# A change to a kernel

A Trainium2 kernel in raw Bass. Each change is traced through the code before it is run; then its result is given, and at the end why.

## The inputs

From the reference program:

~~~python
kernel_name = 'mk_decoder_postln_d1_seqx_r8_54f13d'
~~~

The reference program's inputs, by name, type and shape:

~~~text
x: float32 [32, 56, 128]
ctx_1024: float32 [32, 1500, 128]
L0_attn_W_in: float32 [128, 128]
L0_attn_b_in: float32 [128]
L0_attn_W_qkva: float32 [2048, 128]
L0_attn_b_qkva: float32 [2048]
L0_attn_W_y: float32 [128, 512]
L0_attn_b_y: float32 [128]
L0_attn_W_out: float32 [128, 128]
L0_attn_b_out: float32 [128]
L0_attn_h0_re: float32 [8, 32, 32]
L0_attn_h0_im: float32 [8, 32, 32]
L0_xattn_Wq: float32 [128, 128]
L0_xattn_Wk: float32 [128, 128]
L0_xattn_Wv: float32 [128, 128]
L0_xattn_Wo: float32 [128, 128]
L0_ffn_attn_mask: bool [512, 512]
L0_ffn_Wg: float32 [128, 16]
L0_ffn_Wq: float32 [16, 128, 64]
L0_ffn_bq: float32 [16, 64]
L0_ffn_Wkv: float32 [16, 128, 128]
L0_ffn_bkv: float32 [16, 128]
L0_ffn_Wo: float32 [16, 64, 128]
L0_ffn_bo: float32 [128]
L0_ffn_ln_g: float32 [128]
L0_ffn_ln_b: float32 [128]
~~~

## The kernel

This version passes the check below. Parts that the changes do not touch are left out, as marked.

~~~python
from contextlib import ExitStack
import numpy as np
import concourse.bass as bass
from concourse import mybir
F32 = mybir.dt.float32
F32R = mybir.dt.float32r
ACT = mybir.ActivationFunctionType
ALU = mybir.AluOpType
AX = mybir.AxisListType
BATCH, TIME, DM = 32, 56, 128
HEADS, DH = 8, 32
PAIRS = HEADS // 2
TP = 64
GB = 4
GROUPS = BATCH // GB
PB = PAIRS * GB
GT = GB * TIME
# ... lines 18 to 33 left out
def spread(ap, axis, count):
    ap = ap.unsqueeze(axis)
    shape = list(ap.shape)
    shape[axis] = count
    return ap.broadcast_to(shape)
class Chain:
    def __init__(self, eng, sem, base):
        self.eng, self.sem, self.base, self.n = eng, sem, base, 0
# ... lines 42 to 46 left out
FILLS = [(0, "VB", 0), (0, "VB", 1), (1, "VB", 2), (1, "VB", 3), (1, "Z", 0), (2, "QB", 0), (2, "QB", 1),
         (3, "QB", 2), (3, "QB", 3), (3, "U", 0), (4, "VA", 0), (4, "VA", 1), (5, "VA", 2), (5, "VA", 3),
         (5, "A", 0), (5, "A", 1), (6, "QA", 0), (6, "QA", 1), (6, "O", 0), (6, "O", 1), (7, "QA", 2), (7, "QA", 3)]
RING = {(kind, k): i % 2 for i, (_, kind, k) in enumerate(FILLS)}
# ... lines 51 to 57 stand in the diff
    HALF = PAIRS // 2
    HB = HALF * GB
    LAST = GROUPS - 1
    with ExitStack() as ctx:
        def sb(name, shape):
            return ctx.enter_context(nc.sbuf_tensor("m_" + name, shape, F32))
        def sem(name):
            return ctx.enter_context(nc.semaphore("m_" + name))
# ... lines 66 to 70 left out
        bcol = sb("bcol", [128, 2])
        wv, bv = sb("wv", [128, 512]), sb("bv", [128, 512])
# ... lines 73 to 76 left out
        uT = sb("uT", [128, GB, TP])
        uS = sb("uS", [128, GB, SLOTS, 32])
        ag = sb("ag", [128, 2, 8, TP])
        mag, root = sb("mag", [128, 8 * TP]), sb("root", [128, 8 * TP])
        qk = sb("qk", [128, 4, PAIRS, GB, TP])
# ... lines 82 to 87 left out
        gd = sb("gd", [128, 3, PAIRS, GB, TP])
# ... lines 89 to 95 left out
        v1 = sb("v1", [128, GB * 2, 512])
        sm = sb("sm", [128, 2, 2, GB, 2, TP])
        ysb = sb("ysb", [128, PAIRS, GB, 2, TIME])
        z2 = sb("z2", [128, GT])
# ... lines 100 to 103 left out
        s_x, s_ident, s_front, s_load = sem("x_loaded"), sem("ident_loaded"), sem("front_loaded"), sem("rest_loaded")
# ... lines 105 to 107 left out
        s_pfill, s_pevac = sem("fills_for_act"), sem("fills_read_by_act")
        s_vfill, s_vevac = sem("fills_for_dve"), sem("fills_read_by_dve")
        s_silu, s_us = sem("silu_ready"), sem("slot_u_ready")
        s_sq, s_mag, s_root, s_inv, s_rho = sem("squares"), sem("mag2_ready"), sem("root_ready"), sem("inv_ready"), sem("rho_ready")
        s_pp, s_gates = sem("phases_ready"), sem("gates_ready")
# ... lines 113 to 118 stand in the diff
        s_dve, s_pool = sem("dve_chain"), sem("pool_chain")
        s_bout = sem("bout_added")
        s_pads, s_h0pad, s_signs, s_h0sign = sem("pads_set"), sem("h0_zeroed"), sem("signs_set"), sem("h0_signed")
        s_stats = sem("stats_ready")
        s_ln, s_root1, s_x1 = sem("ln_chain"), sem("rstd_root"), sem("x1_ready")
# ... lines 124 to 129 stand in the diff
            ahead = {"VB": 0, "QB": 1, "VA": 1, "U": 2, "A": 2, "QA": 2}[kind]
# ... lines 131 to 138 stand in the diff
            for _, other, j in FILLS:
                if (other, j) == (kind, k):
                    return fills_before(g, dve) + n
                n += (other in TO_DVE) == dve and has(other, g)
        def ahead_index(kind, g, k):
            dve = kind in TO_DVE
            return sum((other in TO_DVE) == dve for other, _, _ in AHEAD[:AHEAD.index((kind, g, k))])
        def silu_index(g, kind):
# ... lines 147 to 160 stand in the diff
            x_v = io["x"].rearrange("(j two) t d -> (two t) j d", two=2)
            sp.dma_start(x1[:, 0:4, :], x_v[:, 0:4, :]).then_inc(s_x0, 16)
            sp.dma_start(win[:], io["w_inT"]).then_inc(s_front, 16)
            sp.dma_start(bcol[:], io["b_col"]).then_inc(s_front, 16)
            sp.dma_start(wgate[:], io["w_gate"]).then_inc(s_front, 16)
            sp.dma_start(bgate[:], io["b_gate"]).then_inc(s_front, 16)
            sp.dma_start(wqk[:], io["w_qk"]).then_inc(s_load, 16)
            sp.dma_start(bqk[:], io["b_qk"]).then_inc(s_load, 16)
            sp.dma_start(wv[:], io["w_v"]).then_inc(s_load, 16)
            sp.dma_start(bv[:], io["b_v"].partition_broadcast(128)).then_inc(s_load, 16)
            sp.dma_start(mask[:], io["mask"]).then_inc(s_load, 16)
# ... lines 172 to 178 left out
            def spread_gates(j, half):
                for hh in range(2):
                    for odd in range(2):
                        for r in range(2):
                            rows = slice(64 * hh + 32 * r, 64 * hh + 32 * r + 32)
                            sp.dma_start(gd[rows, :, 2 * half + odd, :, :].rearrange("p g b t -> p g (b t)"),
                                         gx[64 * hh + 32 * odd:64 * hh + 32 * odd + 32, :, GB * half:GB * half + GB, :].rearrange(
                                             "p g b t -> p g (b t)")).then_inc(s_exp[half], 16)
            def spread_group(j):
                sp.wait_ge(s_gates, j + 1)
                sp.wait_ge(s_rho, j + 1)
                for half in range(2):
                    sp.wait_ge(s_h0, 2 * j + half - 1) if not (isinstance(j, int) and j == 0) else None
# ... lines 192 to 196 left out
        def _(pe):
            held = {0: None, 1: None}
            def fill(kind, g, k, index, bank):
                if held[bank] is not None:
                    pe.wait_ge(*held[bank])
                out = pb[bank]
                if kind == "U":
                    pe.matmul(out[:, 0:GT], win[:], xT[:, bass.ds(g * GT, GT)], start=True, stop=True).then_inc(s_pfill, 1)
                if kind == "A":
                    for c in range(2):
                        m = pe.matmul(out[:, c * GT:(c + 1) * GT], wgate[:, k, c, :], uT[:, :, 0:TIME], start=(c == 0), stop=(c == 1),
                                      skip_group_check=True)
                    m.then_inc(s_pfill, 1)
                if kind in ("QA", "QB"):
                    for c in range(2):
                        m = pe.matmul(out[:, c * GT:(c + 1) * GT], wqk[:, k, 2 * (kind == "QB") + c, :], uT[:, :, 0:TIME],
                                      start=(c == 0), stop=(c == 1), skip_group_check=True)
                    m.then_inc(s_pfill, 1)
                if kind in ("VA", "VB"):
                    cols = slice(256 * (kind == "VB"), 256 * (kind == "VB") + 256)
# ... lines 217 to 223 stand in the diff
                                      start=(i == 0), stop=(i == 2 * PAIRS - 1))
                    m.then_inc(s_pfill, 1)
                if kind == "O":
                    pe.matmul(out[0:ROWS, 0:DM], z2[:, k * ROWS:(k + 1) * ROWS], wout[:], start=True, stop=True).then_inc(s_vfill, 1)
                held[bank] = (s_vevac, index + 1) if kind in TO_DVE else (s_pevac, 2 * index + 2)
            def scores(step):
                pair, tile = step // 2, step % 2
                for b in range(GB):
                    pbi = pair * GB + b
                    for hh in range(2):
                        rows = slice(64 * hh, 64 * hh + 64)
                        bank = pb[2 + hh][:, :].rearrange("p (b v t) -> p b v t", b=GB, v=2)
                        for q in range(4):
                            slot, prt = 4 * tile + q, slice(32 * q, 32 * q + 32)
                            if slot < 6:
                                h = HALVES[slot]
                                out = bank[prt, b, :, :].rearrange("p v (n two h) -> p v n two h", two=2, h=h)[:, :, :, 1, :]
                                lhs = kl[rows, slot, pbi, :] if h > 1 else kv[rows, pbi, 0:TP:2]
                                rhs = ql[rows, slot, :, pbi, :].rearrange("p v (n h) -> p v n h", h=h)
                            else:
                                d = slice(32 * (slot - 6), 32 * (slot - 6) + 32)
                                out, lhs, rhs = bank[prt, b, :, d], kv[rows, pbi, d], qv[rows, :, pbi, d]
                            m = pe.matmul(out, lhs, rhs, start=True, stop=True, skip_group_check=True)
                m.then_inc(s_S, 1)
            def mix(g, step):
                pair, tile = step // 2, step % 2
                pe.wait_ge(s_mask, 8 * g + step + 2)
                for b in range(GB):
                    for hh in range(2):
                        u = 2 * pair + hh
                        m = pe.matmul(pb[4 + pair][64 * hh:64 * hh + 64, b * 2 * TIME:(b + 1) * 2 * TIME].rearrange("p (v t) -> p v t", v=2),
                                      v1[:, 2 * b + tile, 64 * u:64 * u + 64], sm[:, step % 2, hh, b, :, 0:TIME],
                                      start=False, stop=True, skip_group_check=True)
                m.then_inc(s_Y, 1)
            def initial(g, half):
                pe.wait_ge(s_lev, 2 * g + half + 1)
                pe.wait_ge(s_klev, 2 * g + half + 1)
                if not isfirst(g):
                    pe.wait_ge(s_yev, 4 * g - 2 + 2 * half)
                for pair in range(HALF * half, HALF * half + HALF):
                    m = pe.matmul(pb[4 + pair][:, 0:2 * GT].rearrange("p (b v t) -> p b v t", b=GB, v=2)[:, :, 0, :], h0[:, pair, :],
                                  qf[:, pair, :, 0:TIME], start=True, stop=True, skip_group_check=True)
                m.then_inc(s_h0, 1)
            def body(g):
                initial(g, 0)
# ... lines 269 to 278 stand in the diff
                    if step + 1 < 8:
                        scores(step + 1)
                    for at, kind, k in FILLS:
                        if at != step or not has(kind, g):
                            continue
                        if kind == "Z":
                            pe.wait_ge(s_yev, 4 * g)
                        if (kind, k) == ("VA", 0):
                            pe.wait_ge(s_us, 8 * g + 16)
                        if (kind, k) == ("A", 0):
                            pe.wait_ge(s_silu, silu_index(g, "U") + 1)
                        if (kind, k) == ("O", 0):
                            pe.wait_ge(s_silu, silu_index(g, "Z") + 1)
                        fill(kind, g + 2 if kind == "U" else g, k, fill_index(g, kind, k), RING[kind, k])
            pe.wait_ge(s_ident, 16)
            pe.wait_ge(s_x0, 16)
            for j in range(TILES):
# ... lines 296 to 300 left out
                if j == 3:
                    pe.wait_ge(s_front, 64)
                    pe.wait_ge(s_xt, 1)
                    fill("U", 0, 0, 0, 0)
            pe.wait_ge(s_silu, 1)
            pe.wait_ge(s_xt, 4)
            for i, (kind, g, k) in enumerate(AHEAD):
                if i == 0:
                    continue
                if (kind, g, k) == ("QA", 0, 0):
                    pe.wait_ge(s_signs, 4)
                if (kind, k) == ("VA", 0):
                    pe.wait_ge(s_load, 144)
                    pe.wait_ge(s_us, 8)
                if (kind, g, k) == ("A", 1, 0):
                    pe.wait_ge(s_silu, 2)
                fill(kind, g, k, ahead_index(kind, g, k), i % 2)
            pe.wait_ge(s_h0sign, 2)
            body(0)
            with pe.Fori(1, GROUPS - 2) as g:
                for i, k in ((0, 2), (1, 3)):
                    held[i] = (s_pevac, 2 * fills_before(g, False) - 2 + 2 * i)
                body(g)
            for i in range(2):
                held[i] = (s_pevac, 2 * fills_before(GROUPS - 2, False) - 2 + 2 * i)
# ... lines 326 to 335 stand in the diff
                t = pe.transpose(pb[4 + j // 4][:, (j % 4) * ROWS:(j % 4 + 1) * ROWS], x1[:, j, :], ident[0:ROWS, 0:ROWS])
                if j % 4 == 3:
                    t.then_inc(s_x1T_ps, 1)
        @block.scalar
        def _(act):
# ... lines 341 to 343 left out
            act.dma_start(bout[:], io["b_out"].partition_broadcast(128)).then_inc(s_load, 16)
            act.dma_start(wout[:], io["w_outT"]).then_inc(s_load, 16)
            act.dma_start(wy[:], io["w_yT"]).then_inc(s_load, 16)
            act.dma_start(keep["hmask"][:], io["hmask"]).then_inc(s_load, 16)
            def silu(idx, count, bank, bias):
                act.wait_ge(s_pfill, count + 1)
                if not (isinstance(idx, int) and idx == 0):
                    act.wait_ge(s_silu, idx)
                act.activation(silu_a[:], bank[:, 0:GT], ACT.Sigmoid, bias=bias).then_inc(s_pevac, 1)
                act.activation(silu_b[:], bank[:, 0:GT], ACT.Identity, bias=bias).then_inc(s_pevac, 1)
            def read(kind, g, k, index, bank):
# ... lines 355 to 361 stand in the diff
                        pair = HALF * (kind == "QB") + c
                        i = act.activation(qk[:, k, pair, :, 0:TIME], src, ACT.Identity,
                                           bias=bqk[:, 4 * k + pair:4 * k + pair + 1])
                    i.then_inc(s_pevac, 1)
            def slot_tokens(g, idx):
                act.wait_ge(s_silu, idx + 1)
                for slot in range(SLOTS):
# ... lines 369 to 374 left out
                    act.activation(dst, src, ACT.Copy).then_inc(s_us, 1)
            def squares(g, gates_read):
                act.wait_ge(s_pevac, gates_read)
                for r in range(2):
                    act.activation(sq[:, r, :], ag[:, r, :, :].rearrange("p c t -> p (c t)"), ACT.Square).then_inc(s_sq, 1)
            def roots(g):
                act.wait_ge(s_mag, g + 1)
                act.activation(root[:], mag[:], ACT.Sqrt).then_inc(s_root, 1)
            def y_out(g, pair):
# ... lines 384 to 394 stand in the diff
                    for k in range(4):
                        read("QB", g + 1, k, fill_index(g, "QB", k), RING["QB", k])
# ... lines 397 to 402 stand in the diff
                    for k in range(2):
                        read("A", g + 2, k, fill_index(g, "A", k), RING["A", k])
                    act.wait_ge(s_gates, g + 2)
                    act.wait_ge(s_rho, g + 2)
                    squares(g + 2, 2 * fill_index(g, "A", 1) + 2)
# ... lines 408 to 410 left out
                    for k in range(4):
                        read("QA", g + 2, k, fill_index(g, "QA", k), RING["QA", k])
                y_out(g, 3)
            for i, (kind, g, k) in enumerate(AHEAD):
                index = ahead_index(kind, g, k)
                if kind == "U":
                    act.wait_ge(s_front, 64)
                    silu(g, index, pb[i % 2], bcol[:, 0:1])
# ... lines 419 to 425 stand in the diff
                        act.wait_ge(s_pp, 1)
                    if (kind, g, k) == ("QA", 1, 0):
                        act.wait_ge(s_qv, 1)
                        act.wait_ge(s_kv, 1)
                    read(kind, g, k, index, i % 2)
                if (kind, k) == ("A", 1):
                    act.wait_ge(s_gates, g) if g else None
                    act.wait_ge(s_rho, g) if g else None
                    squares(g, 2 * index + 2)
                    roots(g)
            body(0)
            with act.Fori(1, GROUPS - 2) as g:
# ... lines 438 to 444 stand in the diff
        def _(pool):
            pool.memset(uT[:], 0.0).then_inc(s_pads, 1)
# ... lines 447 to 449 left out
            def silu(count, out):
                pool.wait_ge(s_pevac, 2 * count + 2)
                pool.tensor_tensor(out, silu_a[:].rearrange("p (b t) -> p b t", b=GB),
                                   silu_b[:].rearrange("p (b t) -> p b t", b=GB), ALU.mult).then_inc(s_silu, 1)
            def half_of(a, half):
                return a[:, HALF * half:HALF * half + HALF].rearrange("p a b t -> p (a b t)")
            def rho(g, base):
                c = Chain(pool, s_pool, base)
                pool.wait_ge(s_inv, g + 1)
                if not isfirst(g):
# ... lines 460 to 465 left out
            def turn_k(g, half, base):
# ... lines 467 to 469 left out
                pool.wait_ge(s_pevac, qk_read(g, half))
# ... lines 471 to 474 left out
                if not isfirst(g):
                    pool.wait_ge(s_S, 8 * g - 4 + 4 * half)
                pool.tensor_tensor(kv[:, HB * half:HB * half + HB].rearrange("p c t -> p (c t)"), ka, kb, ALU.add).then_inc(s_kv, 1)
                return c.n
            def levels_k(g, half, base):
# ... lines 480 to 483 left out
                for h in HALVES[::-1][1:]:
                    slot = HALVES.index(h)
# ... lines 486 to 493 left out
                    else:
                        c.step(pool.tensor_tensor(ko, ks, sv[:, :, 0, :], ALU.mult))
                        c.wait()
                        total = rk[:].rearrange("p (n two h) -> p n two h", two=2, h=h)[:, :, 1, h - 1]
                        c.step(pool.tensor_tensor(sv[:, :, 0, :], sv[:, :, 0, :], spread(total, 2, h), ALU.mult))
# ... lines 499 to 504 stand in the diff
                w = wqk[:, kind].rearrange("p a (hh r d) -> p a hh r d", hh=2, r=2)[:, :, :, 1, :]
                pool.tensor_scalar(w, w, -1.0, None, ALU.mult).then_inc(s_signs, 1)
# ... lines 507 to 509 left out
            h0im = h0[:].rearrange("p a (hh r e) -> p a hh r e", hh=2, r=2)[:, :, :, 1, :]
            pool.tensor_scalar(h0im, h0im, sign, None, ALU.mult).then_inc(s_h0sign, 1)
            pool.tensor_scalar(wy[:, 1, :, :], wy[:, 1, :, :], sign, None, ALU.mult).then_inc(s_h0sign, 1)
# ... lines 513 to 518 stand in the diff
            n += rho(1, n)
            pool.wait_ge(s_load, 16 * 9)
            pool.wait_ge(s_xt_ps, 4)
            pool.tensor_tensor(x1[:], x1[:], spread(bout[0:ROWS, :], 1, TILES), ALU.add).then_inc(s_bout, 1)
            START, STEPS = n, 2 * (2 + 12) + 1
            def body(g):
# ... lines 525 to 532 stand in the diff
                    pool.wait_ge(s_us, 8 * g + 16)
                    silu(fill_index(g, "U", 0), uT[:, :, 0:TIME])
# ... lines 535 to 540 stand in the diff
            with pool.Fori(1, GROUPS - 2) as g:
# ... lines 542 to 549 stand in the diff
            def cmul_split(c, t, out0, out1):
                c.step(dve.tensor_tensor(out0, t[0][0], t[1][1], ALU.subtract))
                c.step(dve.tensor_tensor(out1, t[0][1], t[1][0], ALU.add))
            def squares(g):
                dve.wait_ge(s_sq, 2 * g + 2)
                if not isfirst(g):
                    dve.wait_ge(s_rho, g)
                dve.tensor_tensor(mag[:], sq[:, 0, :], sq[:, 1, :], ALU.add).then_inc(s_mag, 1)
            def gates_1(c, g):
                dve.wait_ge(s_root, g + 1)
                c.step(dve.tensor_scalar(den[:], mag[:], 1.0, None, ALU.add))
                c.wait()
                c.step(dve.tensor_tensor(inv[:], root[:], den[:], ALU.mult))
                c.wait()
                c.step(dve.reciprocal(third[:], inv[:]))
                c.wait()
                dve.tensor_tensor(inv[:], third[:], den[:], ALU.mult).then_inc(s_inv, 1)
                dve.wait_ge(s_inv, g + 1)
                t = tmp[:, 1, 0:8 * TP]
                c.step(dve.tensor_tensor(t, inv[:], inv[:], ALU.mult))
                c.wait()
                c.step(dve.tensor_tensor(t, t, mag[:], ALU.mult))
                c.wait()
                c.step(dve.tensor_scalar(t, t, -0.5, 1.5, ALU.mult, ALU.add))
                c.wait()
                c.step(dve.tensor_tensor(inv[:], inv[:], t, ALU.mult))
                c.wait()
                dve.tensor_tensor(pp[:].rearrange("p r c t -> p r (c t)"), ag[:].rearrange("p r c t -> p r (c t)"),
                                  spread(inv[:], 1, 2), ALU.mult).then_inc(s_pp, 1)
            def eighths(t):
                return t.rearrange("p r c (n j) -> p r (c n) j", j=8)
            def gates_2(c, g):
                run, one = eighths(gx[:, 1:3]), eighths(pp[:])
                dve.wait_ge(s_pp, g + 1)
                if not isfirst(g):
# ... lines 585 to 589 left out
                for j in range(1, 8):
                    c.step(dve.tensor_tensor(ta, run[:, :, :, j - 1], spread(one[:, 0, :, j], 1, 2), ALU.mult))
                    c.step(dve.tensor_tensor(tb, run[:, :, :, j - 1], spread(one[:, 1, :, j], 1, 2), ALU.mult))
# ... lines 593 to 595 left out
            def gates_3(c, g):
# ... lines 597 to 601 left out
                for n in range(1, 8):
                    c.step(dve.tensor_tensor(ta, bp[:, :, :, n - 1], spread(run[:, 0, :, n - 1, 7], 1, 2), ALU.mult))
                    c.step(dve.tensor_tensor(tb, bp[:, :, :, n - 1], spread(run[:, 1, :, n - 1, 7], 1, 2), ALU.mult))
# ... lines 605 to 610 stand in the diff
                for r in range(2):
                    c.step(dve.tensor_tensor(ta[:, r], run[:, r], spread(b[:, 0], 2, 8), ALU.mult))
                    c.step(dve.tensor_tensor(tb[:, r], run[:, r], spread(b[:, 1], 2, 8), ALU.mult))
# ... lines 614 to 616 left out
                dve.tensor_tensor(run[:, 1], ta[:, 1], tb[:, 0], ALU.add).then_inc(s_gates, 1)
            def turn_q(c, g, half):
                k = 2 * g + half
                dve.wait_ge(s_exp[half], 128 * g + 128)
                if not (isfirst(g) and half == 0):
                    dve.wait_ge(s_klev, k)
                pre = gd[:, 0, HALF * half:HALF * half + HALF].rearrange("p a b t -> p (a b t)")
                two = suf[:].rearrange("p (n two) -> p n two", two=2)
                dve.tensor_copy(rk[:], pre).then_inc(s_rk, 1)
# ... lines 626 to 632 stand in the diff
                out = qv[:, :, HB * half:HB * half + HB].rearrange("p v c t -> p v (c t)")
                c.step(dve.tensor_tensor(ta, q, spread(cr, 1, 2), ALU.mult))
                c.step(dve.tensor_tensor(tb, q, spread(ci, 1, 2), ALU.mult))
                c.wait()
                if not isfirst(g):
                    dve.wait_ge(s_S, 8 * g - 4 + 4 * half)
                dve.tensor_tensor(out[:, 0], ta[:, 0], tb[:, 1], ALU.subtract).then_inc(s_turn, 1)
                dve.tensor_tensor(out[:, 1], ta[:, 1], tb[:, 0], ALU.add).then_inc(s_qv, 1)
            def levels(c, g, half, sizes):
                pre = gd[:, 0, HALF * half:HALF * half + HALF].rearrange("p a b t -> p (a b t)")
                if sizes[0] == 1:
                    dve.wait_ge(s_rk, 3 * (2 * g + half) + 3)
                    dve.wait_ge(s_turn, 2 * g + half + 1)
                    dve.wait_ge(s_qv, 2 * g + half + 1)
                for h in sizes:
                    slot = HALVES.index(h)
                    pv = pre.rearrange("p (n two h) -> p n two h", two=2, h=h)
                    for v in range(2):
                        qs = qv[:, v, HB * half:HB * half + HB].rearrange("p c (n two h) -> p (c n) two h", two=2, h=h)[:, :, 1, :]
                        qo = ql[:, slot, v, HB * half:HB * half + HB].rearrange("p c (n h) -> p (c n) h", h=h)
                        c.step(dve.tensor_tensor(qo, qs, pv[:, :, 1, :], ALU.mult))
                    c.wait()
                    c.step(dve.tensor_tensor(pv[:, :, 1, :], pv[:, :, 1, :], spread(pv[:, :, 0, h - 1], 2, h), ALU.mult))
# ... lines 656 to 666 stand in the diff
                    dve.wait_ge(s_Y, 8 * g + step - 1)
                dve.tensor_tensor(sm[:, step % 2].rearrange("p u b v t -> p (u b v) t"),
# ... lines 669 to 674 stand in the diff
                    dve.wait_ge(s_vfill, index + tl + 1)
                    dve.tensor_tensor(tokens, pb[banks[tl]][0:ROWS, 0:DM], tokens, ALU.add).then_inc(s_vevac, 1)
                    dve.wait_ge(s_vevac, index + tl + 1)
                    dve.bn_stats(stats[:, row, :].rearrange("p a d -> p (a d)"), tokens).then_inc(s_stats, 1)
# ... lines 679 to 681 left out
            c = Chain(dve, s_dve, 0)
            squares(0)
# ... lines 684 to 736 stand in the diff
            STEPS = body(0, START)
            with dve.Fori(1, GROUPS - 2) as g:
                body(g, START + STEPS * g)
# ... lines 740 to 746 stand in the diff
            dve.wait_ge(s_ln, TILES)
            dve.tensor_scalar(rstd[:], mv[:, :, 1], EPS, None, ALU.add).then_inc(s_ln, 1)
# ... lines 749 to 756 left out
def cross(nc, io, keep, late, psum, pb):
# ... lines 758 to 761 left out
    with ExitStack() as ctx:
        def sb(name, shape, dt=F32):
            return ctx.enter_context(nc.sbuf_tensor("x_" + name, shape, dt))
        def sem(name):
            return ctx.enter_context(nc.semaphore("x_" + name))
# ... lines 767 to 795 left out
        def _(sp):
            for dst, src in ((wq, "xq3"), (wk, "xk"), (wvx, "xv"), (wo, "xo")):
                sp.dma_start(dst[:], io[src]).then_inc(s_w, 16)
            def context(m, par):
                sp.dma_start(raw[par][:], io["ctx"][m].rearrange("(p k) d -> p k d", k=KT_N) if isinstance(m, int) else
                             io["ctx"][bass.ds(m, 1)].rearrange("a (p k) d -> p (a k) d", k=KT_N)).then_inc(s_ctx[par], 16)
            def stack(par):
                for part, half in enumerate((khi, khi, klo)):
                    for q in range(QN):
                        sp.dma_start(k3[par][32 * part:32 * part + 32, q, :].bitcast(F32), half[par][32 * q:32 * q + 32, :].bitcast(F32)).then_inc(s_k3[par], 16)
# ... lines 806 to 814 left out
                sp.dma_start(dst, src).then_inc(late["sem"], 16)
# ... lines 816 to 830 left out
            sp.wait_ge(late["sem"], 16 * len(late["loads"]))
        @block.tensor
        def _(pe):
# ... lines 834 to 842 left out
            def transposes(m, par, c, f):
                if c == 0:
                    pe.wait_ge(s_ctx[par], 16 * (m // 2 + 1) if isinstance(m, int) else 8 * (m - par) + 16)
# ... lines 846 to 863 left out
            def piece(n, par, k, f, has_v, has_tk):
                if k < 3 and has_v:
                    vals(1 - par, k, f)
                elif k >= 3 and has_tk:
# ... lines 868 to 899 left out
            def batch(n, par, first, has_v, has_tk):
# ... lines 901 to 903 left out
                for k in range(KT_N):
# ... lines 905 to 913 left out
                    if k == 2 and par == 0 and not first:
                        out_proj((n - 1) // 2 if isinstance(n, int) else pair_of[0] - 1)
                    if k >= 1:
                        if k == 1:
                            pe.wait_ge(s_read, 2 + (sfill(n) - 6 if not (isinstance(n, int) and n == 0) else 9))
# ... lines 919 to 931 left out
        def _(act):
            act.sem_inc(s_act, 2)
            for f in range(16):
                q, c = f // 4, f % 4
                act.wait_ge(s_qf, f + 1)
                act.activation(qr[:, q, c * 4 * ROWS:(c + 1) * 4 * ROWS], pb[f % 4][0:96, 0:4 * ROWS], ACT.Copy).then_inc(s_qhi, 1)
            def k_hi(par, c, f, bank):
                act.wait_ge(s_stage, f + 1)
                act.activation(khi[par][:, c * CH:(c + 1) * CH], bank[:, 0:CH], ACT.Copy).then_inc(s_khi, 1)
# ... lines 941 to 963 left out
        def _(dve):
# ... lines 965 to 974 left out
            def blocks(n, par):
                src = qr[:, :, bass.ds(n * TIME, TIME)].bitcast(F32)
                dve.tensor_tensor(qbd[par][:], spread(src, 2, HQ),
                                  keep["hmask"][0:96, 0:HQ].unsqueeze(1).unsqueeze(3).broadcast_to([96, QN, HQ, TIME]), ALU.mult).then_inc(s_qbd, 1)
            def t_read(par, c, f, bank):
                dve.wait_ge(s_stage, f + 1)
                dve.tensor_copy(ctxT[par][:, c * CH:(c + 1) * CH], bank[:, 0:CH]).then_inc(s_read, 1)
            def k_lo(par, c, f, bank, khis):
                dve.wait_ge(s_khi, khis)
                dve.tensor_tensor(klo[par][:, c * CH:(c + 1) * CH], bank[:, 0:CH],
                                  khi[par][:, c * CH:(c + 1) * CH].bitcast(F32), ALU.subtract).then_inc(s_read, 1)
            def v_read(par, c, f, bank):
                dve.wait_ge(s_stage, f + 1)
                dve.tensor_copy(vx[par][:, 4 * c:4 * c + 4, :], bank[0:KP, :].rearrange("p (t d) -> p t d", t=4)).then_inc(s_read, 1)
            def tk(m, par, f, p):
                for k, what in enumerate(("T0", "T1", "K0", "T2", "K1", "K2")):
                    c, bank = int(what[1]), bank_stage[(p + k) % 2]
                    if what[0] == "T":
                        t_read(par, c, f + k, bank)
                    else:
                        k_lo(par, c, f + k, bank, 3 * m + c + 1)
# ... lines 996 to 1014 left out
            def residual(i):
                row = bass.ds(i, 1)
                dve.wait_ge(s_out, i + 1)
                dve.tensor_tensor(x1[:, row, :].rearrange("p a d -> p (a d)"), pb[7][0:ROWS, 0:DM],
                                  x1[:, row, :].rearrange("p a d -> p (a d)"), ALU.add).then_inc(s_res, 1)
                dve.wait_ge(s_res, i + 1)
                dve.bn_stats(stats[:, row, :].rearrange("p a d -> p (a d)"), x1[:, row, :].rearrange("p a d -> p (a d)")).then_inc(s_stats, 1)
            def pair(i, last):
                batch(2 * i, 0, True, not last, i)
                if not (isinstance(i, int) and i == 0):
                    residual(i - 1)
# ... lines 1026 to 1030 left out
            residual(TILES - 1)
# ... lines 1032 to 1035 left out
            dve.tensor_scalar(rstd[:], mv[:, :, 1], EPS, None, ALU.add).then_inc(s_ln, 1)
# ... lines 1037 to 1041 left out
def experts(nc, io, keep, late, psum, pb):
# ... lines 1043 to 1045 left out
    with ExitStack() as ctx:
        def sb(name, shape, dt=F32):
            return ctx.enter_context(nc.sbuf_tensor("e_" + name, shape, dt))
        def sem(name):
            return ctx.enter_context(nc.semaphore("e_" + name))
# ... lines 1051 to 1082 left out
        s_y_ps, s_var, s_root, s_res, s_outn, s_fin = (sem(n) for n in ("scattered", "variance", "root", "residual", "out_normed", "out_stored"))
# ... lines 1084 to 1181 left out
        def _(dve):
# ... lines 1183 to 1191 left out
            dve.tensor_tensor(lg[:], L, spread(red[:], 2, EX), ALU.subtract).then_inc(s_sub, 1)
            dve.wait_ge(s_exp, 1)
            c.step(dve.tensor_reduce(red[:], lg[:], AX.X, ALU.add))
# ... lines 1195 to 1198 left out
            for h in range(CAP):
                dve.tensor_tensor(pr[:, 0:KL, h, :], lg[:], spread(red[:], 2, EX), ALU.mult).then_inc(s_pr, 1)
            iota = spread(w["iota"][:], 1, 16)
# ... lines 1202 to 1204 left out
            for rnd, idx in enumerate((i1, i2)):
                c.step(dve.tensor_reduce(m1[:], sc[:], AX.X, ALU.max))
                c.wait()
                c.step(dve.tensor_tensor(t1[:], sc[:], spread(m1[:], 2, BATCH), ALU.is_equal))
# ... lines 1209 to 1213 left out
                if rnd == 0:
                    c.step(dve.tensor_tensor(t1[:], iota, spread(idx[:], 2, BATCH), ALU.is_equal))
                    c.wait()
                    c.step(dve.scalar_tensor_tensor(sc[:], t1[:], -4.0, sc[:], ALU.mult, ALU.add))
# ... lines 1218 to 1227 left out
            dve.tensor_tensor(oh[:], iota, spread(i1[:], 2, BATCH), ALU.is_equal).then_inc(s_oh, 1)
# ... lines 1229 to 1234 left out
            for e in range(EX):
                dve.wait_ge(s_qkv_ps, e + 1)
                dve.tensor_tensor(qkv[:, e, :, :], pb[4 + e % 4][0:TIME, 0:CAP * 192].rearrange("l (c x) -> l c x", c=CAP),
                                  spread(w["bqkv"][:, e, :], 1, CAP), ALU.add).then_inc(s_qkv, 1)
            dve.wait_ge(s_qkv, EX)
            for i in range(CAP):
                for j in range(CAP):
                    c.step(dve.tensor_tensor(ta[:], qkv[:, :, i, 0:EDH], qkv[:, :, j, EDH:2 * EDH], ALU.mult))
                    c.wait()
                    dve.tensor_reduce(att[:, :, i, j], ta[:], AX.X, ALU.add).then_inc(s_att, 1)
# ... lines 1245 to 1256 left out
            for i in range(CAP):
# ... lines 1258 to 1260 left out
                dve.tensor_tensor(av[:, i, :, :], ta[:], tb[:], ALU.add).then_inc(s_av, 1)
# ... lines 1262 to 1265 left out
            for f in range(8):
# ... lines 1267 to 1269 left out
                dve.tensor_tensor(ao[:, c0:c0 + 7:2, :], pb[4 + f % 4][0:TIME, :].rearrange("l (s d) -> l s d", s=4),
                                  spread(w["bo"][0:TIME, :], 1, 4), ALU.add).then_inc(s_ao, 1)
# ... lines 1272 to 1275 left out
            for r in range(2):
# ... lines 1277 to 1283 left out
                dve.tensor_scalar(rstd[:], mv[:, :, 1], EPS, None, ALU.add).then_inc(s_var, 1)
# ... lines 1285 to 1304 left out
        psum = ctx.enter_context(nc.psum_tensor("psum", [128, 8 * 512], F32))
        pb = [psum[:, 512 * i:512 * i + 512] for i in range(8)]
# ... lines 1307 to 1377 left out
~~~

## The check

Each version is built for the chip and then run in the instruction-level simulator with its race detector on. The run must end, and the outputs must be finite and agree with the reference within bounds. A version can fail by a data race, a semaphore race, a deadlock, NaN or inf, wrong values, a read of memory that it has not written, or a refusal by the build. The simulator fills memory that was never written with NaN and refuses most reads of bytes that still belong to an earlier tile.

## Change 1, to the kernel above

~~~diff
--- before.py
+++ after.py
@@ -51,7 +51,7 @@
 AHEAD = [("U", 0, 0), ("A", 0, 0), ("A", 0, 1), ("QA", 0, 0), ("QA", 0, 1), ("QA", 0, 2), ("QA", 0, 3),
          ("QB", 0, 0), ("QB", 0, 1), ("QB", 0, 2), ("QB", 0, 3), ("VA", 0, 0), ("VA", 0, 1), ("VA", 0, 2), ("VA", 0, 3),
          ("U", 1, 0), ("A", 1, 0), ("A", 1, 1), ("QA", 1, 0), ("QA", 1, 1), ("QA", 1, 2), ("QA", 1, 3)]
-TO_DVE = ("VA", "VB", "O")
+TO_DVE = ("O",)
 def mixer(nc, io, keep, psum, pb):
     x1, xT = keep["x1"], keep["xT"]
     ident = keep["ident"]
@@ -113,6 +113,7 @@
         s_exp = [sem("gates_spread0"), sem("gates_spread1")]
         s_rk = sem("rho_for_pool")
         s_turn = sem("q_turned_first")
+        s_v = sem("v_ready")
         s_qv, s_kv, s_lev, s_klev = sem("q_turned"), sem("k_turned"), sem("q_levels"), sem("k_levels")
         s_S, s_mask, s_Y, s_yev = sem("scores_filled"), sem("scores_masked"), sem("y_step_done"), sem("y_read")
         s_h0 = sem("h0_added")
@@ -124,6 +125,8 @@
         s_x1T_ps, s_x1T = sem("x1T_in_psum"), sem("x1T_ready")
         def isfirst(g):
             return isinstance(g, int) and g == 0
+        def isfinal(g):
+            return isinstance(g, int) and g == LAST
         def has(kind, g):
             if kind in ("Z", "O"):
                 return not isfirst(g)
@@ -131,8 +134,8 @@
             return not (isinstance(g, int) and g + ahead > LAST)
         def fills_before(g, dve):
             if dve:
-                return 4 if isfirst(g) else 2 + 10 * g
-            return 18 if isfirst(g) else 17 + 12 * g if not (isinstance(g, int) and g == LAST) else 17 + 12 * (g - 1) + 5
+                return 0 if isfirst(g) else 2 * g - 2
+            return len(AHEAD) if isfirst(g) else 21 + 20 * g if not isfinal(g) else 21 + 20 * (g - 1) + 13
         def fill_index(g, kind, k):
             dve = kind in TO_DVE
             n = 0
@@ -147,14 +150,12 @@
             if isinstance(g, int) and g == LAST:
                 return 14
             return 1 + 2 * g if kind == "Z" else 2 + 2 * g
-        def isfinal(g):
-            return isinstance(g, int) and g == LAST
         def qk_read(g, half):
             if isinstance(g, int) and (g == 0 or (g == 1 and half == 0)):
                 return 2 * ahead_index("QB" if half else "QA", g, 3) + 2
             if half == 0:
                 return 2 * (fills_before(g - 1, False) if not isinstance(g, int) else fill_index(g - 2, "QA", 3) + 1)
-            return 2 * (fill_index(g - 1, "QB", 3) + 1 if isinstance(g, int) else fills_before(g, False) - 7)
+            return 2 * (fill_index(g - 1, "QB", 3) + 1 if isinstance(g, int) else fills_before(g, False) - 11)
         block = ctx.enter_context(nc.Block())
         @block.sync
         def _(sp):
@@ -217,7 +218,7 @@
                     for tile in range(2):
                         m = pe.matmul(out[:, 256 * tile:256 * tile + 256], uS[:, k, 4 * tile:4 * tile + 4, :], wv[:, cols],
                                       start=(tile == 0), stop=(tile == 1), skip_group_check=True)
-                    m.then_inc(s_vfill, 1)
+                    m.then_inc(s_pfill, 1)
                 if kind == "Z":
                     for i in range(2 * PAIRS):
                         m = pe.matmul(out[:, 0:GT], wy[:, i % 2, i // 2, :], ysb[:, i // 2, :, i % 2, :],
@@ -269,10 +270,9 @@
                 scores(0)
                 for step in range(8):
                     if step == 0:
-                        pe.wait_ge(s_vevac, ahead_index("VA", 0, 3) + 1 if isfirst(g) else
-                                   fills_before(g, True))
+                        pe.wait_ge(s_v, 8 * g + 4)
                     if step == 4:
-                        pe.wait_ge(s_vevac, fill_index(g, "VB", 3) + 1)
+                        pe.wait_ge(s_v, 8 * g + 8)
                     mix(g, step)
                     if step == 3:
                         initial(g, 1)
@@ -326,10 +326,10 @@
             body(GROUPS - 2)
             body(LAST)
             pe.wait_ge(s_yev, 4 * GROUPS)
-            fill("Z", LAST, 0, fills_before(LAST, False) + 1, 0)
+            fill("Z", LAST, 0, fills_before(LAST, False) + 5, 0)
             pe.wait_ge(s_silu, 16)
             for k in range(2):
-                fill("O", LAST, k, fills_before(LAST, True) + 6 + k, k)
+                fill("O", LAST, k, fills_before(LAST, True) + 2 + k, k)
             for j in range(TILES):
                 if j % 4 == 0:
                     pe.wait_ge(s_x1, j + 4)
@@ -355,7 +355,10 @@
                 act.wait_ge(s_pfill, index + 1)
                 for c in range(2):
                     src = pb[bank][:, c * GT:(c + 1) * GT].rearrange("p (b t) -> p b t", b=GB)
-                    if kind == "A":
+                    if kind in ("VA", "VB"):
+                        half = kind == "VB"
+                        i = act.activation(v1[:, 2 * k + c, 256 * half:256 * half + 256], pb[bank][:, 256 * c:256 * c + 256], ACT.Copy)
+                    elif kind == "A":
                         i = act.activation(ag[:, k, c * GB:(c + 1) * GB, 0:TIME], src, ACT.Identity,
                                            bias=bgate[:, 2 * k + c:2 * k + c + 1])
                     else:
@@ -384,11 +387,15 @@
                 act.wait_ge(s_Y, 8 * g + 2 * pair + 2)
                 act.activation(ysb[:, pair, :, :, :].rearrange("p b v t -> p (b v t)"), pb[4 + pair][:, 0:2 * GT], ACT.Copy).then_inc(s_yev, 1)
             def body(g):
+                if not isfirst(g):
+                    act.wait_ge(s_Y, 8 * g)
+                for k in range(4):
+                    read("VB", g, k, fill_index(g, "VB", k), RING["VB", k])
                 if has("Z", g):
                     silu(silu_index(g, "Z"), fill_index(g, "Z", 0), pb[RING["Z", 0]], bcol[:, 1:2])
                 y_out(g, 0)
                 if has("QB", g):
-                    act.wait_ge(s_vfill, fill_index(g, "VB", 3) + 1)
+                    act.wait_ge(s_pfill, fill_index(g, "VB", 3) + 1)
                     slot_tokens(g + 1, 1 if isfirst(g) else silu_index(g - 1, "U") if isinstance(g, int) else 2 * g)
                     act.wait_ge(s_qv, 2 * g + 2)
                     act.wait_ge(s_kv, 2 * g + 2)
@@ -397,6 +404,9 @@
                 if has("U", g):
                     silu(silu_index(g, "U"), fill_index(g, "U", 0), pb[RING["U", 0]], bcol[:, 0:1])
                 y_out(g, 1)
+                if has("VA", g):
+                    for k in range(4):
+                        read("VA", g + 1, k, fill_index(g, "VA", k), RING["VA", k])
                 y_out(g, 2)
                 if has("A", g):
                     act.wait_ge(s_pp, g + 2)
@@ -419,7 +429,7 @@
                     if g == 0:
                         act.wait_ge(s_pads, 3)
                         slot_tokens(0, 0)
-                if kind == "A" or kind in ("QA", "QB"):
+                else:
                     if (kind, g, k) == ("QA", 0, 0):
                         act.wait_ge(s_signs, 4)
                     if (kind, g, k) == ("A", 1, 0):
@@ -438,7 +448,7 @@
                 body(g)
             body(GROUPS - 2)
             body(LAST)
-            silu(15, fills_before(LAST, False) + 1, pb[0], bcol[:, 1:2])
+            silu(15, fills_before(LAST, False) + 5, pb[0], bcol[:, 1:2])
             act.wait_ge(s_ln, TILES + 1)
             act.activation(rstd[:], rstd[:], ACT.Sqrt).then_inc(s_root1, 1)
         @block.gpsimd
@@ -499,6 +509,20 @@
                         c.wait()
                 return c.n
             pool.wait_ge(s_pads, 3)
+            def values(g, half):
+                kind = "VB" if half else "VA"
+                for k in range(4):
+                    if isfirst(g) and not half:
+                        count = ahead_index("VA", 0, k) + 1
+                    elif half:
+                        count = fill_index(g, kind, k) + 1
+                    elif isinstance(g, int):
+                        count = fill_index(g - 1, kind, k) + 1
+                    else:
+                        count = fills_before(g, False) - 6 - (3 - k)
+                    pool.wait_ge(s_pevac, 2 * count)
+                    part = v1[:, 2 * k:2 * k + 2, 256 * half:256 * half + 256]
+                    pool.tensor_tensor(part, part, spread(bv[:, 256 * half:256 * half + 256], 1, 2), ALU.add).then_inc(s_v, 1)
             silu(0, uT[:, :, 0:TIME])
             pool.wait_ge(s_load, 16 * 9)
             for kind in (0, 3):
@@ -513,6 +537,7 @@
             n = rho(0, 0)
             n += turn_k(0, 0, n)
             n += levels_k(0, 0, n)
+            values(0, 0)
             pool.wait_ge(s_pfill, ahead_index("QB", 0, 3) + 1)
             pool.wait_ge(s_us, 8)
             silu(ahead_index("U", 1, 0), uT[:, :, 0:TIME])
@@ -525,8 +550,9 @@
                 n = START + STEPS * g - isfinal(g)
                 n += turn_k(g, 1, n)
                 n += levels_k(g, 1, n)
+                values(g, 1)
                 if has("Z", g):
-                    pool.wait_ge(s_vfill, fill_index(g, "VB", 0)) if not isfirst(g) else None
+                    pool.wait_ge(s_vfill, fills_before(g, True)) if not (isinstance(g, int) and g == 1) else None
                     silu(fill_index(g, "Z", 0), z2[:].rearrange("p (b t) -> p b t", b=GB))
                 if has("U", g):
                     pool.wait_ge(s_pfill, fill_index(g, "QB", 3) + 1)
@@ -535,6 +561,7 @@
                 if not isfinal(g):
                     n += turn_k(g + 1, 0, n)
                     n += levels_k(g + 1, 0, n)
+                    values(g + 1, 0)
                 if has("U", g):
                     n += rho(g + 2, n)
             body(0)
@@ -542,8 +569,8 @@
                 body(g)
             body(GROUPS - 2)
             body(LAST)
-            pool.wait_ge(s_vfill, fills_before(LAST, True) + 6)
-            silu(fills_before(LAST, False) + 1, z2[:].rearrange("p (b t) -> p b t", b=GB))
+            pool.wait_ge(s_vfill, fills_before(LAST, True) + 2)
+            silu(fills_before(LAST, False) + 5, z2[:].rearrange("p (b t) -> p b t", b=GB))
         @block.vector
         def _(dve):
             dve.memset(psum[:, 1024:2048], 0.0).then_inc(s_mask, 1)
@@ -605,6 +632,7 @@
                     c.wait()
                     cmul_split(c, ((ta[:, 0], ta[:, 1]), (tb[:, 0], tb[:, 1])), bp[:, 0, :, n], bp[:, 1, :, n])
                     c.wait()
+            def gates_4(c, g):
                 run, b = eighths(gx[:, 1:3]), bp[:].rearrange("p r c n -> p r (c n)")
                 ta = tmp[:, :, 0:512].rearrange("p r (m j) -> p r m j", j=8)
                 tb = tmp[:, :, 512:1024].rearrange("p r (m j) -> p r m j", j=8)
@@ -626,7 +654,7 @@
                 dve.tensor_copy(two[:, :, 0], pre.rearrange("p (n two) -> p n two", two=2)[:, :, 1]).then_inc(s_rk, 1)
                 dve.memset(two[:, :, 1], 1.0).then_inc(s_rk, 1)
                 dve.wait_ge(s_pevac, qk_read(g, half))
-                dve.wait_ge(s_gates, g + 1 + (half == 1 and not isfinal(g)))
+                dve.wait_ge(s_gates, g + 1)
                 q = qk[:, 0:2, HALF * half:HALF * half + HALF].rearrange("p k a b t -> p k (a b t)")
                 cr, ci = (gd[:, i, HALF * half:HALF * half + HALF].rearrange("p a b t -> p (a b t)") for i in (1, 2))
                 ta, tb = (tmp[:, i].rearrange("p (v x) -> p v x", v=2) for i in range(2))
@@ -656,11 +684,6 @@
                     c.wait()
                 if sizes[-1] == 32:
                     dve.tensor_tensor(pre, qv[:, 0, HB * half:HB * half + HB].rearrange("p c t -> p (c t)"), pre, ALU.mult).then_inc(s_lev, 1)
-            def values(kind, index, k, bank):
-                half = kind == "VB"
-                dve.wait_ge(s_vfill, index + 1)
-                dve.tensor_tensor(v1[:, 2 * k:2 * k + 2, 256 * half:256 * half + 256], pb[bank][:, :].rearrange("p (a c) -> p a c", a=2),
-                                  spread(bv[:, 256 * half:256 * half + 256], 1, 2), ALU.add).then_inc(s_vevac, 1)
             def masked(g, step):
                 dve.wait_ge(s_S, 8 * g + step + 1)
                 if not (isfirst(g) and step < 2):
@@ -669,6 +692,7 @@
                                   psum[:, 1024:2048].rearrange("p (n t) -> p n t", t=TP),
                                   spread(mask[:, step % 2, :], 1, 4 * GB), ALU.mult).then_inc(s_mask, 1)
             def residual(j0, index, banks):
+                dve.wait_ge(s_bout, 1)
                 for tl in range(2):
                     row = bass.ds(j0 + tl, 1)
                     tokens = x1[:, row, :].rearrange("p a d -> p (a d)")
@@ -684,53 +708,41 @@
             gates_1(c, 0)
             gates_2(c, 0)
             gates_3(c, 0)
-            dve.wait_ge(s_load, 16 * 9)
-            for k in range(4):
-                values("VA", ahead_index("VA", 0, k), k, AHEAD.index(("VA", 0, k)) % 2)
+            gates_4(c, 0)
             turn_q(c, 0, 0)
             levels(c, 0, 0, [1, 2, 4, 8, 16, 32])
             squares(1)
             gates_1(c, 1)
             gates_2(c, 1)
-            dve.wait_ge(s_bout, 1)
             START = c.n
             def body(g, base):
                 c = Chain(dve, s_dve, base)
                 masked(g, 0)
+                turn_q(c, g, 1)
+                levels(c, g, 1, [1, 2])
+                masked(g, 1)
+                levels(c, g, 1, [4, 8, 16, 32])
+                masked(g, 2)
                 if has("QB", g):
                     gates_3(c, g + 1)
-                if not isfirst(g):
-                    dve.wait_ge(s_Y, 8 * g)
-                for k in range(2):
-                    values("VB", fill_index(g, "VB", k), k, RING["VB", k])
-                masked(g, 1)
-                turn_q(c, g, 1)
-                for k in range(2, 4):
-                    values("VB", fill_index(g, "VB", k), k, RING["VB", k])
-                levels(c, g, 1, [1, 2, 4])
-                masked(g, 2)
-                levels(c, g, 1, [8, 16, 32])
                 masked(g, 3)
+                if has("QB", g):
+                    gates_4(c, g + 1)
                 masked(g, 4)
+                masked(g, 5)
                 if has("QB", g):
                     turn_q(c, g + 1, 0)
-                    for k in range(4):
-                        if k == 2:
-                            masked(g, 5)
-                        values("VA", fill_index(g, "VA", k), k, RING["VA", k])
                     levels(c, g + 1, 0, [1, 2, 4])
-                else:
-                    masked(g, 5)
+                if has("A", g):
+                    squares(g + 2)
                 masked(g, 6)
                 if has("QB", g):
                     levels(c, g + 1, 0, [8, 16, 32])
                 if has("A", g):
-                    squares(g + 2)
+                    gates_1(c, g + 2)
+                masked(g, 7)
                 if has("O", g):
                     residual(2 * g - 2, fill_index(g, "O", 0), [RING["O", k] for k in range(2)])
-                if has("A", g):
-                    gates_1(c, g + 2)
-                masked(g, 7)
                 if has("A", g):
                     gates_2(c, g + 2)
                 return c.n
@@ -740,7 +752,7 @@
             n = START + STEPS * (GROUPS - 2)
             n += body(GROUPS - 2, n)
             body(LAST, n)
-            residual(2 * LAST, fills_before(LAST, True) + 6, (0, 1))
+            residual(2 * LAST, fills_before(LAST, True) + 2, (0, 1))
             dve.wait_ge(s_stats, TILES)
             for j in range(TILES):
                 dve.bn_aggr(mv[:, j, :], stats[:, j, :]).then_inc(s_ln, 1)
~~~

### Trace

1. The hunks, in order.
 - `TO_DVE` shrinks to `("O",)`, so VA and VB count on `s_pfill`/`s_pevac`.
 - New semaphore `s_v`; `isfinal` moves up.
 - `fills_before` gets new constants; `qk_read` subtracts 11 in place of 7.
 - PE: V fills increment `s_pfill`; mixes wait on `s_v`; the tail indices become +5 and +2.
 - Act: `read` copies VA/VB from banks 0/1 into `v1`; the body gains those reads and a wait on `s_Y`; the AHEAD branch becomes `else`.
 - Pool: `values` adds `bv` in place in `v1`; the `s_vfill` waits change.
 - DVE: `values` and the `s_load` wait go; `gates_3` is split; turn, levels, squares, `gates_1` and residual are reordered; the `s_bout` wait moves into `residual`.

2. Counts. AHEAD has 22 entries, none to DVE, so `fills_before(0, False)` = 22. Body 0 has VB4, QB4, U, VA4, A2, QA4 = 19, giving 41 = 21+20·1. A middle body adds Z, 20. Before g=6 there are 141. Body 6 drops U, A and QA: VB4, Z, QB4, VA4 = 13, giving 154 = 21+120+13. Body 7 has VB4 and Z, so the tail Z is 154+5 = 159, matching PE, act and pool. O: none in body 0, two in each later body, so `2*g - 2`. Before body 7 that is 12, and the tail is 14. The counts agree.

3. Does act drain fills in PE order? PE: VB0-3, Z, QB0-3, U, VA0-3, A0-1, QA0-3. Act: VB, Z silu, QB, U silu, VA, A, QA. They are the same, with two `s_pevac` increments per fill. Symbolic holds at loop entry: QA2 is index fb-2 on bank 0, wait 2fb-2; QA3 is on bank 1, wait 2fb. The lines give exactly that. O0/O1 sit in banks 0/1 between QA1 and QA2, and QA2 waits for `s_vevac` through `held`. Bank reuse is ordered, and act and DVE never touch one fill's bank together.

4. `qk_read`, half 1: after QB3 come U, VA4, A2, QA4 = 11, matching `- 11`. Half 0, symbolic g+1: `2 * fills_before(g)`; at g=1 that is 82, all of body 0 through QA3. Correct.

5. Pool `values` counts. Symbolic g+1: after VA3 of body g come A2 and QA4 = 6, so VA3 wants fb-6 and VAk wants fb-6-(3-k). Integer g uses `fill_index(g - 1, ...)`; for g=7, VA0 is 141+4+1+4 = 150. VB uses its own body. Both copies (c=0,1) precede `2 * count`. Shapes are [128,2,256] on each side, all SBUF, legal for GpSimd. `bv` is loaded: pool waits for `s_load` 16*9 earlier.

6. `v1` reuse. Steps 0-3 use u = 0-3, columns 0-255 (VA); steps 4-7 use 256-511 (VB). Act overwrites VB columns after `act.wait_ge(s_Y, 8 * g)`, which is mix 7 of the previous group. VA(g+1) reads follow `y_out(g, 1)`, which waits for `s_Y` 8g+4, mix 3 done. `s_v`: 4 after the prologue, 8 after `values(0, 1)`, 12 after `values(1, 0)`; PE wants 8g+4 and 8g+8. Pool's in-place add precedes those mixes, so it also precedes the overwrite.

7. Does removal of DVE's `s_load` wait expose `mask`? `masked(0, 0)` first waits for `s_S` 1. PE increments it in `scores`, issued after its own `pe.wait_ge(s_load, 144)` for VA. Five sp loads plus four act loads make 9·16 = 144, so the mask DMA is ordered before the read through PE. `x1` plus `bout` is covered by `dve.wait_ge(s_bout, 1)` in `residual`.

8. `tmp` after the reordering. The Trainium skill says the drain does not make a same-engine read-after-write safe on VectorE, so waits matter. `gates_4(g+1)` ends with reads of `tmp` that increment `s_gates` to g+2. The next writer is `turn_q(g+1, 0)`, which waits for `s_gates` ≥ (g+1)+1 = g+2. `turn_q(g, 1)` now precedes `gates_3(g+1)`, so g+1 suffices. After each turn, `levels` waits for `s_turn` and `s_qv` before `gates_3` or `gates_1` writes `tmp`. `gates_3` ends with `c.wait()`, so `bp` is complete for `gates_4`, and `run`, `b`, `ta`, `tb` are redefined there. The end of `gates_2` is left out.

9. Deadlock at group start, g=3. PE waits for `s_v` 28, from `values(3, 0)` in pool's body 2; its VA reads were filled at steps 4-5 and need no later mix. DVE does masked 0, turn half 1 (klev 7, already given), levels 1 and 2, masked 1. PE fills VB0-1 after mix 0, then passes mix 1 and fills VB2-3 and Z. Act passes `s_Y` 24 since `y_out(2, 3)` already needed it. Pool finishes `levels_k(3, 1)`, then VB values, giving `s_v` 32 for step 4. No cycle.

10. DVE's `squares(g + 2)` now stands before `masked(g, 6)`. Can act supply `s_sq`? A fills sit at PE step 5, needing mask through step 5, `s_us` 8g+16 and pool's U silu. That silu needs QB3 (step 3) and precedes pool's next turn. Act's A path needs `s_Y` 8g+6 (mix 5), `s_gates` g+2 from `gates_4` and `s_rho` g+2 from pool's prior body. All come before masked 6. `gates_1(g+2)` needs only `roots`, fed by that `s_mag`. It closes, save for act's lines 408 to 410, left out and unchanged.

11. `residual` after masked 7: score 7 is issued before QA0, QA1 and O in step 6, so masked 7 does not need O. QA2 waits for `s_vevac` after mix 7, and residual then runs. In the tail, Z on bank 0 waits for O0 of body 7, evacuated there.

12. `mag`/`third` reuse: `squares` waits for `s_rho` g+2, so pool has finished rho(g+1). `z2`: pool waits for `s_vfill` 2g-2, i.e. 0 at g=1 and 2 at g=2 after two O fills; the tail waits for 14. `uS`: act waits for `s_pfill` of VB3 before `slot_tokens(g+1)`.

13. Prologue: pool's `values(0, 0)` waits for VA reads, which PE fills before U1; act reaches them without pool's later work. `A(1, 0)` waits for `s_silu` 2, after those values. Chains: the removed and added values never step a chain; body 0 and a middle body take equal DVE steps, since `residual` uses none. Pool's 29 stands.

14. Weighing: no fault appears in the printed lines. The riskiest access is act's write of VA(g+1) into `v1`, closed by `y_out(g, 1)`'s wait for `s_Y` 8g+4, with the `mask` read next, closed by PE's load wait before `s_S`. The rest risk is in the omitted heads of `gates_2`, `gates_3` and `turn_k`. The forecast is a pass.

Verdict before the run: it passes the check (chance of passing: 85 in 100).

### Result

The version passed the check.

## Why change 1 passed

A near version failed with a data race:

~~~text
PsumBankConflict: PSUM bank conflict (core 0): Activation READ(psum) and the earlier DVE READ(psum) both use PSUM bank 0, partitions 0-31, and nothing orders them: the earlier instruction is DVE instruction #1110 and engine Activation is only synchronized with DVE instructions through #1109.
Prior Instruction I-4158 : DVE TensorTensor wait:S[m_fills_for_dve]>=13 out=[dt.float32@x1_set+1536:[[2048, 112], [1, 128]]] in=[dt.float32@psum_set:[[4096, 112], [1, 128]], dt.float32@x1_set+1536:[[2048, 112], [1, 128]]] op=AluOpType.add  update:S[m_fills_read_by_dve]++1
[cut]
~~~

From that version to this one (the hunks that bear on the fault; 4 others are left out):

~~~diff
--- before.py
+++ after.py
@@ -327,5 +327,5 @@
             body(LAST)
             pe.wait_ge(s_yev, 4 * GROUPS)
-            fill("Z", LAST, 0, fills_before(LAST, False) + 1, 0)
+            fill("Z", LAST, 0, fills_before(LAST, False) + 5, 0)
             pe.wait_ge(s_silu, 16)
             for k in range(2):
@@ -449,5 +449,5 @@
             body(GROUPS - 2)
             body(LAST)
-            silu(15, fills_before(LAST, False) + 1, pb[0], bcol[:, 1:2])
+            silu(15, fills_before(LAST, False) + 5, pb[0], bcol[:, 1:2])
             act.wait_ge(s_ln, TILES + 1)
             act.activation(rstd[:], rstd[:], ACT.Sqrt).then_inc(s_root1, 1)
@@ -571,5 +571,5 @@
             body(LAST)
             pool.wait_ge(s_vfill, fills_before(LAST, True) + 2)
-            silu(fills_before(LAST, False) + 1, z2[:].rearrange("p (b t) -> p b t", b=GB))
+            silu(fills_before(LAST, False) + 5, z2[:].rearrange("p (b t) -> p b t", b=GB))
         @block.vector
         def _(dve):
~~~

The easiest place to break is the tail `Z`. With VA and VB now counted on `s_pfill`, body 7 holds five non-DVE fills (VB0-3 and Z), indices 154 to 158. The last `Z` is therefore `fills_before(LAST, False) + 5` = 159.

The act `silu` waits for `s_pfill` 160, which only that `Z` matmul group completes. PE issues it after `held[0]` made it wait for `s_vevac` 13, the increment of DVE's read of O0 in bank 0. Act's read of bank 0 thus follows DVE's read.

The near version kept `+ 1`, giving 155: act waits for `s_pfill` 156, already met by VB1 of body 7. Its other gates, `s_silu` 15 and `y_out(7, 3)`, do not wait for the residual. Act can then read bank 0 beside DVE's add. The message names that add: wait on `m_fills_for_dve` >= 13, output `x1_set+1536`, which is row 12 = 2·7-2. The message cuts the Activation instruction, so the tail `silu` is the likely partner. PE and pool carried the same stale index.

The deciding rule comes from the message and the Trainium skill's PSUM page: two engines on one bank and quadrant must be ordered, reads against reads included. Four other hunks between the two versions are not printed, so the rest of the near version cannot be compared here.

On a chip. No chip run of this version is shown, and a pass in the simulator leaves that open.

The trace in hindsight. The forecast was right. Step 2 decided it: it counted 22, 41, 141 and 154, and placed the tail `Z` at 159 on PE, act and pool. Steps 3 and 11 added the bank order, the latter with Z on bank 0 waiting for O0 of body 7. Step 14 named `v1` as the riskiest access, while the near run points to the tail's bank 0; the counts that protect it were nonetheless in the trace. Step 8 left the end of `gates_2` open, step 10 relied on unseen act lines and step 14 on the omitted heads; the pass settles these for the simulator only.

To carry over. When fill kinds move from one engine's counter to another's, recount every hand-written tail index, such as `fills_before(LAST, False) + 5`. Check that the wait it forms is met only by the fill being read, since a stale lower index lets one engine read a PSUM bank another still reads.
